# A change to a kernel

A Trainium2 kernel in raw Bass. Each change is traced through the code before it is run; then its result is given, and at the end why.

## The inputs

From the reference program:

~~~python
kernel_name = 'mk_seq_postln_d1_jaxref_r8_254fb9'
_drawn_inputs = setup_inputs
def setup_inputs(seed: int=0):
    np.random.seed(seed)
    _w = jnp.asarray
    def _L0_attn_setup():
        import jax, jax.numpy as jnp
        import numpy as np
        NUM_HEADS = 16
        HIDDEN = 128
        HEAD = HIDDEN // NUM_HEADS
        key = jax.random.key(seed)
        k1, k2 = jax.random.split(key)
        embeddings = jax.random.normal(k1, (4, 256, HIDDEN), dtype=jnp.float32)
        w_qkv = jax.random.normal(k2, (HIDDEN, 3 * HIDDEN), dtype=jnp.float32) * (1.0 / np.sqrt(HIDDEN))
        return {'embeddings': embeddings, 'w_qkv': w_qkv}
    _L0_attn_in = _L0_attn_setup()
    def _L0_ffn_setup():
        import jax, jax.numpy as jnp
        import numpy as np
        B, S, D = (2, 64, 128)
        E, K, I = (16, 8, 128)
        I_SH = 128
        ROUTE_SCALE = 2.826
        key = jax.random.key(seed)
        ks = jax.random.split(key, 8)
        s = 0.02
        return {'x': jax.random.normal(ks[0], (B, S, D), dtype=jnp.float32), 'gate_w': jax.random.normal(ks[1], (E, D), dtype=jnp.float32) * s, 'expert_bias': jnp.zeros((E,), dtype=jnp.float32), 'w_gate': jax.random.normal(ks[2], (E, I, D), dtype=jnp.float32) * s, 'w_up': jax.random.normal(ks[3], (E, I, D), dtype=jnp.float32) * s, 'w_down': jax.random.normal(ks[4], (E, D, I), dtype=jnp.float32) * s, 'shared_gate_w': jax.random.normal(ks[5], (I_SH, D), dtype=jnp.float32) * s, 'shared_up_w': jax.random.normal(ks[6], (I_SH, D), dtype=jnp.float32) * s, 'shared_down_w': jax.random.normal(ks[7], (D, I_SH), dtype=jnp.float32) * s}
    _L0_ffn_in = _L0_ffn_setup()
    _d = {'L0_attn_embeddings': _L0_attn_in['embeddings'], 'L0_attn_w_qkv': _L0_attn_in['w_qkv'], 'L0_ffn_gate_w': _L0_ffn_in['gate_w'], 'L0_ffn_expert_bias': _L0_ffn_in['expert_bias'], 'L0_ffn_w_gate': _L0_ffn_in['w_gate'], 'L0_ffn_w_up': _L0_ffn_in['w_up'], 'L0_ffn_w_down': _L0_ffn_in['w_down'], 'L0_ffn_shared_gate_w': _L0_ffn_in['shared_gate_w'], 'L0_ffn_shared_up_w': _L0_ffn_in['shared_up_w'], 'L0_ffn_shared_down_w': _L0_ffn_in['shared_down_w']}
    _x0 = _d['L0_attn_embeddings']
    _d['L0_attn_embeddings'] = jax.random.normal(jax.random.fold_in(jax.random.key(seed), 1), (8, 512, 128), dtype=_x0.dtype)
    del _x0
    return _d
def setup_inputs(seed=0):
    import zlib
    import numpy as np
    out = dict(_drawn_inputs(seed))
    spreads = {'L0_ffn_expert_bias': (0.0, 0.8)}
    factors = {'L0_ffn_gate_w': 8.0,
     'L0_ffn_w_gate': 8.0,
     'L0_ffn_w_up': 8.0,
     'L0_ffn_w_down': 8.0,
     'L0_ffn_shared_gate_w': 8.0,
     'L0_ffn_shared_up_w': 8.0,
     'L0_ffn_shared_down_w': 8.0}
    for name, (base, spread) in spreads.items():
        noise = np.random.default_rng([zlib.crc32(name.encode()), seed]).standard_normal(out[name].shape)
        drawn = base * np.exp(spread * noise) if base else spread * noise
        out[name] = jnp.asarray(drawn.astype(out[name].dtype))
    for name, factor in factors.items():
        out[name] = (out[name] * factor).astype(out[name].dtype)
    return out
~~~

## The kernel

This version passes the check below. Parts that the changes do not touch are left out, as marked.

~~~python
import math
from contextlib import ExitStack
import concourse.bass as bass
from concourse import mybir
F32 = mybir.dt.float32
F32R = mybir.dt.float32r
ALU = mybir.AluOpType
ACT = mybir.ActivationFunctionType
AX_X = mybir.AxisListType.X
P = 128
BATCHES, SEQ, HIDDEN = 8, 512, 128
HEADS, HEAD = 16, 8
TILES = SEQ // P
GROUP = 4
GROUPS = HEADS // GROUP
UNITS = BATCHES * GROUPS
PAIR = 2
ROWS = 32
SHIFT_ROW = 3 * HEAD
AHEAD = 2
UNIT = TILES * GROUP
SCORES = GROUPS * UNIT
TURN = 56
SCORE_SLOT = [i % 3 if i < TURN else (TURN - i) % 3 for i in range(SCORES)]
BANKS = 4
WINDOW = 3
WEIGH_AFTER = [11, 14, 20, 23, 26, 29, 32, 35, 41, 44, 47, 50, 56, 59, 62, SCORES + 2]
MAX_AFTER = [2, 20, 32, 50]
QK_AFTER = [5, 8]
V_AFTER = 17
CONTEXT_AFTER = [38, 53]
# ... lines 32 to 52 left out
USES = bank_uses()
BANK = {use: n % BANKS for n, use in enumerate(USES)}
# ... lines 55 to 67 left out
def bank_user_before(use, first, last, ahead=False):
    n = USES.index(use) - BANKS
    while n >= 0 and not used_in(USES[n], first, last, ahead):
        n -= BANKS
    if n >= 0:
        return USES[n], 0
    if ahead:
        return None
    n += len(USES)
    while not used_in(USES[n], False, False, first):
        n -= BANKS
    return USES[n], 1
V_COLUMN = [j * ROWS // PAIR for j in range(PAIR)]
EXPERTS, TOP_K = 16, 8
NETS = EXPERTS + 1
ROUTE_SCALE = 2.826
EPS = 1e-5
STRUCK = -3e38
DMA = 16
ATT_SCALE = 1.0 / math.sqrt(HIDDEN)
def slot_user_before(i):
    j = i - 1
    while SCORE_SLOT[j % SCORES] != SCORE_SLOT[i]:
        j -= 1
    return j
def q_head_tile(i):
    return (i + 2) % GROUP, i // GROUP % TILES
def slot_loads(times):
    return DMA * 2 * times
def build(nc, x, xT, w_qkv, w_nets, w_downs, gate_wT, expert_bias, out):
    q_rows = nc.dram_tensor("q_rows", [HEADS, ROWS, SEQ], F32).ap()
    k_rows = nc.dram_tensor("k_rows", [HEADS, ROWS, SEQ], F32).ap()
    shift_rows = nc.dram_tensor("shift_rows", [2, GROUP * TILES, P], F32).ap()
    combine_rows = nc.dram_tensor("combine_rows", [EXPERTS, SEQ], F32).ap()
    x_tiles = x.rearrange("b (t p) d -> p (b t) d", p=P)
    out_tiles = out.rearrange("b (t p) d -> p (b t) d", p=P)
    with ExitStack() as whole:
        def keep(name, shape, dt=F32):
            return whole.enter_context(nc.sbuf_tensor(name, shape, dt))
        stream = keep("stream", [P, BATCHES * TILES, HIDDEN])
        nets_high = keep("nets_high", [P, NETS, 2, P], F32R)
        nets_low = keep("nets_low", [P, NETS, 2, P], F32R)
# ... lines 110 to 116 left out
class RouteState:
    def __init__(self, nc, ctx, combine_rows):
        def sb(name, shape, dt=F32):
            return ctx.enter_context(nc.sbuf_tensor(name, shape, dt))
        def sem(name):
            return ctx.enter_context(nc.semaphore(name))
        self.combine_rows = combine_rows
        self.x1 = sb("x1", [P, TILES, HIDDEN])
        self.x1T = sb("x1T", [P, SEQ])
        self.x1T_high = sb("x1T_high", [P, SEQ], F32R)
# ... lines 127 to 168 left out
class ContextState:
    def __init__(self, nc, ctx):
        self.context_T = ctx.enter_context(nc.sbuf_tensor("context_T", [P, PAIR, SEQ], F32))
        self.inverse = ctx.enter_context(nc.sbuf_tensor("inverse", [P, PAIR, TILES, GROUP], F32))
        self.context = ctx.enter_context(nc.sbuf_tensor("context", [P, TILES, PAIR, GROUP, HEAD], F32))
        self.ps_turned = ctx.enter_context(nc.psum_tensor("ps_turned", [P, SEQ], F32))
        self.copied = ctx.enter_context(nc.semaphore("context_copied"))
        self.turned = ctx.enter_context(nc.semaphore("context_turned"))
        self.ready = ctx.enter_context(nc.semaphore("context_ready"))
        self.added = ctx.enter_context(nc.semaphore("context_added"))
def turn_context(pe, c, ident, pair, odd, dst):
    pe.wait_ge(c.copied, pair + 1)
    for t in range(TILES):
        last = pe.transpose(dst[:, t * P:(t + 1) * P], c.context_T[:, odd, t * P:(t + 1) * P], ident[:])
    last.then_inc(c.turned, 1)
def normalise_context(dve, c, pair, wait_added, src):
# ... lines 185 to 196 left out
def add_context(pool, c, stream, pair, b, second):
    pool.wait_ge(c.ready, pair + 1)
    n = PAIR * GROUP * HEAD
    cols = stream[:, bass.ds(b * TILES, TILES), second * n:(second + 1) * n]
    pool.tensor_tensor(cols, cols, c.context[:].rearrange("p t j h e -> p t (j h e)"),
                       ALU.add).then_inc(c.added, 1)
def take_moments(dve, r, tile, i):
    for t in range(TILES):
        dve.bn_stats(r.stats[:, i, t, :], tile(t))
    dve.drain()
    for t in range(TILES):
        last = dve.bn_aggr(r.moments[:, i, t, :], r.stats[:, i, t, :])
    last.then_inc(r.moments_ready[i], 1)
def take_scale(pool, r, b, i):
    pool.wait_ge(r.moments_ready[i], b + 1)
    pool.tensor_tensor(r.shifted[:, i, :], r.moments[:, i, :, 1], r.epsilon[:], ALU.add
                       ).then_inc(r.shifted_ready[i], 1)
    pool.wait_ge(r.shifted_ready[i], b + 1)
    pool.tensor_tensor(r.scale[:, i, :], r.shifted[:, i, :], r.minus_half[:], ALU.pow
                       ).then_inc(r.scale_ready[i], 1)
def normalise(dve, r, dst, tile, b, i, done):
    dve.wait_ge(r.scale_ready[i], b + 1)
    for t in range(TILES):
        last = dve.tensor_scalar(dst[:, t, :], tile(t), r.moments[:, i, t, 0:1], r.scale[:, i, t:t + 1],
                                 ALU.subtract, ALU.mult)
    last.then_inc(done, 1)
def stream_tile(stream, b):
    return lambda t: stream[:, bass.ds(b * TILES + t, 1), :].rearrange("p o d -> p (o d)")
def normalise_stream(dve, r, stream, b, first):
    if not first:
        dve.wait_ge(r.x1_turned, b)
        dve.wait_ge(r.x1_kept, b)
    normalise(dve, r, r.x1, stream_tile(stream, b), b, 0, r.x1_ready)
def keep_x1(pool, r, stream, b):
    pool.wait_ge(r.x1_ready, b + 1)
    pool.tensor_tensor(stream[:, bass.ds(b * TILES, TILES), :], r.x1[:],
                       r.ones[:].rearrange("p (t d) -> p t d", t=TILES), ALU.mult).then_inc(r.x1_kept, 1)
def turn_x1(pe, r, ident, dst, b):
    pe.wait_ge(r.x1_ready, b + 1)
    for t in range(TILES):
        last = pe.transpose(dst[:, t * P:(t + 1) * P], r.x1[:, t, :], ident[:])
    last.then_inc(r.x1_turned, 1)
def copy_x1T(act, r, src, b, first):
    act.wait_ge(r.x1_turned, b + 1)
    if not first:
        act.wait_ge(r.x1T_split, b)
        act.wait_ge(r.gates_ready, b)
    act.copy(r.x1T[:], src[:]).then_inc(r.x1T_ready, 1)
def round_x1T(act, r):
    act.copy(r.x1T_high[:], r.x1T[:]).then_inc(r.x1T_highs, 1)
def split_x1T(dve, r, b):
    dve.wait_ge(r.x1T_highs, b + 1)
    dve.tensor_tensor(r.x1T_low[:], r.x1T[:], r.x1T_high[:].bitcast(F32), ALU.subtract
                      ).then_inc(r.x1T_split, 1)
def gate(pe, r, dst, b):
    pe.wait_ge(r.x1T_ready, b + 1)
    for t in range(TILES):
        last = pe.matmul(dst[:, t * EXPERTS:(t + 1) * EXPERTS], r.x1T[:, t * P:(t + 1) * P],
                         r.gate_w[:], start=True, stop=True)
    last.then_inc(r.gates_ready, 1)
def decay_gates(act, r, src, b):
    act.wait_ge(r.gates_ready, b + 1)
    act.activation(r.decay[:].rearrange("p t e -> p (t e)"), src[:, 0:TILES * EXPERTS], ACT.Exp,
                   scale=-1.0).then_inc(r.decayed, 1)
def select_experts(dve, r, b, part):
# ... lines 262 to 277 left out
    if part == 2:
# ... lines 279 to 286 left out
        dve.scalar_tensor_tensor(out=r.combine[:], in0=r.picked[:], scalar=ROUTE_SCALE,
                                 in1=r.inverse[:].unsqueeze(2).to_broadcast([P, TILES, EXPERTS]),
                                 op0=ALU.mult, op1=ALU.mult).then_inc(r.combine_ready, 1)
def turn_combine(pe, r, ident, dst, b):
    pe.wait_ge(r.combine_ready, b + 1)
    for t in range(TILES):
        last = pe.transpose(dst[0:EXPERTS, t * P:(t + 1) * P], r.combine[:, t, :], ident[:])
    last.then_inc(r.combine_turned, 1)
def copy_combine(act, r, src, b, first):
    act.wait_ge(r.combine_turned, b + 1)
    if not first:
        for loaded in r.weights_loaded:
            act.wait_ge(loaded, DMA * b)
    act.copy(r.combine_T[:], src[0:EXPERTS, :]).then_inc(r.combine_copied, 1)
def write_combine(sp, r, b):
    sp.wait_ge(r.combine_copied, b + 1)
    sp.dma_start(r.combine_rows, r.combine_T[:]).then_inc(r.combine_written, DMA)
    sp.wait_ge(r.combine_written, DMA * (b + 1))
def load_weights(sp, r, i):
    sp.dma_start(r.weights[:, 4 * i:4 * i + 4, :],
                 r.combine_rows[4 * i:4 * i + 4, :].unsqueeze(0).to_broadcast([P, 4, SEQ])
                 ).then_inc(r.weights_loaded[i], DMA)
def attention(nc, r, c, stream, nets_high, nets_low, nets_down, ident, x_tiles, xT, w_qkv,
              w_nets, w_downs, gate_wT, expert_bias, q_rows, k_rows, shift_rows):
    with ExitStack() as ctx:
        def sb(name, shape, dt=F32):
            return ctx.enter_context(nc.sbuf_tensor(name, shape, dt))
        def psum(name, shape):
            return ctx.enter_context(nc.psum_tensor(name, shape, F32))
        def sem(name):
            return ctx.enter_context(nc.semaphore(name))
        q_aug = sb("q_aug", [P, GROUPS, SEQ], F32R)
        k_aug = sb("k_aug", [P, GROUPS, SEQ], F32R)
        v_ones = sb("v_ones", [P, GROUPS, TILES, GROUP, 32])
        probs = sb("probs", [P, TILES, GROUP, SEQ])
        xT_sb = sb("xT_sb", [P, SEQ])
        w_sb = sb("w_sb", [P, 3 * HIDDEN])
        qk_raw = sb("qk_raw", [P, 2, SEQ])
        qk_high = sb("qk_high", [P, 2, SEQ], F32R)
        qk_low = sb("qk_low", [P, 2, SEQ], F32R)
        v_stage = sb("v_stage", [P, TILES, HIDDEN])
        maxima = sb("maxima", [P, 2, GROUP * TILES])
        shift_raw = sb("shift_raw", [GROUP * TILES, P])
        shift = sb("shift", [GROUP * TILES, 2, P], F32R)
        net_raw = sb("net_raw", [P, 2 * P])
        ps_bank = [psum(f"ps_bank{i}", [P, SEQ]) for i in range(BANKS - 1)] + [c.ps_turned]
        ps_k = [psum(f"ps_k{i}", [P, SEQ]) for i in range(3)]
        ps_ctx = psum("ps_ctx", [P, SEQ])
        def bank(*use):
            return ps_bank[BANK[use]]
        xT_loaded = sem("xT_loaded")
        w_loaded = sem("w_loaded")
        stream_loaded = sem("stream_loaded")
        pads_set = sem("pads_set")
        v_pads_set = sem("v_pads_set")
        pads_written = sem("pads_written")
# ... lines 343 to 359 left out
        shift_written = sem("shift_written")
        shift_loaded = sem("shift_loaded")
# ... lines 362 to 369 left out
        def _(sp):
            def load_xT(column):
                sp.dma_start(xT_sb[:], xT[:, bass.ds(column, SEQ)]).then_inc(xT_loaded, DMA)
            def load_slot(g):
                sp.dma_start(k_aug[:, g, :].bitcast(F32),
                             k_rows[g * GROUP:(g + 1) * GROUP].rearrange("h r s -> (h r) s")
                             ).then_inc(slot_loaded[g], DMA)
                sp.dma_start(q_aug[:, g, :].bitcast(F32),
                             q_rows[g * GROUP:(g + 1) * GROUP].rearrange("h r s -> (h r) s")
                             ).then_inc(slot_loaded[g], DMA)
            def write_rows(b):
                def write(rows, part, i, r):
                    sp.dma_start(rows[:, r * HEAD:(r + 1) * HEAD, :], part[:, i, :].bitcast(F32)
                                 ).then_inc(rows_written, DMA)
                sp.wait_ge(qk_highs, 2 * b + 1)
                write(q_rows, qk_high, 0, 0)
                write(q_rows, qk_high, 0, 2)
                sp.wait_ge(qk_split, 2 * b + 1)
                write(q_rows, qk_low, 0, 1)
                sp.wait_ge(qk_highs, 2 * b + 2)
                write(k_rows, qk_high, 1, 0)
                write(k_rows, qk_high, 1, 1)
                sp.wait_ge(qk_split, 2 * b + 2)
                write(k_rows, qk_low, 1, 2)
            def spread_shift(u, g):
                sp.wait_ge(shift_split, u + 1)
                sp.dma_start(shift_rows.rearrange("c m q -> m c q"),
                             shift[:].bitcast(F32)).then_inc(shift_written, DMA)
                sp.wait_ge(shift_written, DMA * (u + 1))
                for h in range(GROUP):
                    r = h * ROWS + SHIFT_ROW
                    sp.dma_start(q_aug[r:r + 2, g, :].bitcast(F32),
                                 shift_rows[:, h * TILES:(h + 1) * TILES, :].rearrange("c t q -> c (t q)")
                                 ).then_inc(shift_loaded, DMA)
            def body(b, first=False, last=False):
                for g in range(GROUPS):
                    u = GROUPS * b + g
                    if g == 0 and not last:
                        column = (b + 1) * SEQ
                        if not first:
                            column = sp.snap(column)
                        sp.wait_ge(v_projected, b + 1)
                        load_xT(column)
                    if not last or g == 0:
                        if not (first and g == 0):
                            sp.wait_ge(scores_k, UNIT * u)
                        if g > 0:
                            sp.wait_ge(rows_written, 6 * DMA * (b + 2))
                        load_slot((g + 3) % GROUPS)
                    if not last or g < GROUPS - 1:
                        spread_shift(u + 1, (g + 1) % GROUPS)
                    if g == 0 and not last:
                        sp.wait_ge(slot_loaded[3], slot_loads(b + 1))
                        write_rows(b + 1)
            load_xT(0)
            sp.dma_start(w_sb[:], w_qkv).then_inc(w_loaded, DMA)
            sp.wait_ge(pads_set, 2)
            sp.dma_start(q_rows[:, SHIFT_ROW:ROWS, :], q_aug[:, 0, :].bitcast(F32)).then_inc(pads_written, DMA)
            sp.dma_start(k_rows[:, SHIFT_ROW:ROWS, :], k_aug[:, 0, :].bitcast(F32)).then_inc(pads_written, DMA)
            write_rows(0)
            sp.wait_ge(pads_written, 2 * DMA)
# ... lines 431 to 451 left out
        def _(pool):
            def place_v(u, g):
                at = V_COLUMN[g % PAIR]
                pool.tensor_tensor(v_ones[:, g, :, :, at:at + HEAD],
                                   v_stage[:, :, g * GROUP * HEAD:(g + 1) * GROUP * HEAD]
                                   .rearrange("p t (h e) -> p t h e", h=GROUP),
                                   r.ones[:, 0:HIDDEN].rearrange("p (t h e) -> p t h e", t=TILES, h=GROUP),
                                   ALU.mult).then_inc(v_placed, 1)
            def split_shift(u):
                pool.wait_ge(shift_staged, u + 1)
                pool.wait_ge(shift_written, DMA * u)
                pool.tensor_tensor(shift[:, 0, :], shift_raw[:], r.ones[0:GROUP * TILES, 0:P], ALU.mult
                                   ).then_inc(shift_high, 1)
                pool.wait_ge(shift_high, u + 1)
                pool.tensor_tensor(shift[:, 1, :], shift_raw[:], shift[:, 0, :].bitcast(F32), ALU.subtract
                                   ).then_inc(shift_split, 1)
            def split_qk(b, i):
                pool.wait_ge(qk_staged, 2 * b + i + 1)
                pool.wait_ge(rows_written, 6 * DMA * b)
                pool.tensor_tensor(qk_high[:, i, :], qk_raw[:, i, :], r.ones[:], ALU.mult
                                   ).then_inc(qk_highs, 1)
                pool.wait_ge(qk_highs, 2 * b + i + 1)
                pool.tensor_tensor(qk_low[:, i, :], qk_raw[:, i, :], qk_high[:, i, :].bitcast(F32), ALU.subtract
                                   ).then_inc(qk_split, 1)
            def load_net(e):
                pool.dma_start(net_raw[:], w_nets[:, bass.ds(e * 2 * P, 2 * P)]).then_inc(net_loaded, DMA)
            def split_net(e):
                high = nets_high[:, bass.ds(e, 1), :, :].rearrange("p a b c -> p (a b c)")
                low = nets_low[:, bass.ds(e, 1), :, :].rearrange("p a b c -> p (a b c)")
                pool.wait_ge(net_loaded, DMA * (e + 1))
                pool.tensor_tensor(high, net_raw[:], r.ones[:, 0:2 * P], ALU.mult).then_inc(net_high, 1)
                pool.wait_ge(net_high, e + 1)
                pool.tensor_tensor(low, net_raw[:], high.bitcast(F32), ALU.subtract).then_inc(net_split, 1)
                pool.wait_ge(net_split, e + 1)
            def body(b, first=False, last=False):
                for g in range(GROUPS):
                    u = GROUPS * b + g
                    if not (last and g == GROUPS - 1):
                        split_shift(u + 1)
                    if not (first and g == 0) and not (last and g > 0):
                        pool.wait_ge(context_step, 4 * u)
                        pool.wait_ge(v_staged, b + 1 if g == 0 else b + 2)
                        place_v(u + 3, (g + 3) % GROUPS)
                    if g == 0 and not last:
                        split_qk(b + 1, 0)
                        split_qk(b + 1, 1)
                    if last and g == 2:
                        take_scale(pool, r, 0, 0)
                        keep_x1(pool, r, stream, 0)
                    if g == 2 and not first:
                        add_context(pool, c, stream, 2 * b - 1, b - 1, 1)
                    if g == 3:
                        add_context(pool, c, stream, 2 * b, b, 0)
                    if first and g > 0:
                        split_net(g - 1)
                        load_net(g)
                    elif not first and not last and g in (1, 3):
                        split_net(2 * b + 1 + g // 2)
                        load_net(2 * b + 2 + g // 2)
                    elif last and g < 2:
                        split_net(NETS - 2 + g)
                        if g == 0:
                            load_net(NETS - 1)
# ... lines 515 to 538 left out
        def _(act):
            def copy_context(pair, odd, first):
                act.wait_ge(context_step, 4 * PAIR * (pair + 1))
                if not first:
                    act.wait_ge(c.turned, pair - 1)
                act.copy(c.context_T[:, odd, :], ps_ctx[:]).then_inc(c.copied, 1)
            def stage_shift(u, src):
                act.wait_ge(maxima_turned, u + 1)
                act.wait_ge(shift_split, u)
                act.copy(shift_raw[:], src[0:GROUP * TILES, 0:P]).then_inc(shift_staged, 1)
            def first_shift(src):
                act.wait_ge(maxima_turned, 1)
                act.copy(shift_raw[:], src[0:GROUP * TILES, 0:P]).then_inc(shift_staged, 1)
                act.copy(shift[:, 0, :], src[0:GROUP * TILES, 0:P]).then_inc(shift_high, 1)
            def stage_qk(b, i, src):
                act.wait_ge(qk_projected, 2 * b + i + 1)
                act.wait_ge(qk_split, 2 * (b - 1) + i + 1)
                act.copy(qk_raw[:, i, :], src[:]).then_inc(qk_staged, 1)
            def first_qk(i, src):
                act.wait_ge(qk_projected, i + 1)
                act.copy(qk_raw[:, i, :], src[:]).then_inc(qk_staged, 1)
                act.copy(qk_high[:, i, :], src[:]).then_inc(qk_highs, 1)
            def stage_v(b, src, first):
                act.wait_ge(v_projected, b + 1)
                if not first:
                    act.wait_ge(v_placed, GROUPS * b)
                act.copy(v_stage[:].rearrange("p t d -> p (t d)"), src[:]).then_inc(v_staged, 1)
            def body(b, first=False, last=False):
                for g in range(GROUPS):
                    u = GROUPS * b + g
                    for t in range(TILES):
                        for h in range(GROUP):
                            i = UNIT * g + 4 * t + h
                            if h == 0 and not (first and g == 0):
                                act.wait_ge(context_step, TILES * (u - 1) + t + 1)
                            act.wait_ge(scores_k, SCORES * b + i + 1)
                            act.activation(probs[:, t, h, :], ps_k[SCORE_SLOT[i]][:], ACT.Exp,
                                           scale=ATT_SCALE).then_inc(exp_done, 1)
                            if i == 2 and not first:
                                copy_context(2 * b - 1, 1, False)
                            if i == 35:
                                copy_context(2 * b, 0, first)
                            if i == QK_AFTER[0] and not last:
                                stage_qk(b + 1, 0, bank("qk", 0))
                            if i == QK_AFTER[1] and not last:
                                stage_qk(b + 1, 1, bank("qk", 1))
                            if i == V_AFTER and not last:
                                stage_v(b + 1, bank("v", 0), False)
                            if i == MAX_AFTER[g] and not (last and g == GROUPS - 1):
                                stage_shift(u + 1, bank("max", g))
                            if i == X1_AFTER and last:
                                copy_x1T(act, r, bank("x1", 0), 0, True)
                            if i == X1_AFTER + 1 and last:
                                act.wait_ge(r.x1T_ready, 1)
                                round_x1T(act, r)
                            if i == GATE_AFTER and last:
                                decay_gates(act, r, bank("gate", 0), 0)
                            if i == COMBINE_AFTER and last:
                                copy_combine(act, r, bank("combine", 0), 0, True)
            first_qk(0, c.ps_turned)
            first_qk(1, ps_ctx)
            stage_v(0, ps_k[0], True)
            first_shift(bank("max", GROUPS - 1))
            body(0, first=True)
            with act.Fori(1, BATCHES - 1) as b:
                body(b)
            body(BATCHES - 1, last=True)
            copy_context(2 * BATCHES - 1, 1, False)
        @block.vector
        def _(dve):
            def take_maximum(u, b, i, parity, wait_turned):
                if wait_turned:
                    dve.wait_ge(maxima_turned, u - 1)
                dve.wait_ge(scores_q, SCORES * b + i + 1)
                h, t = q_head_tile(i)
                dve.tensor_reduce(maxima[:, parity, TILES * h + t:TILES * h + t + 1],
                                  bank("q", (i - UNIT * AHEAD) % SCORES)[:],
                                  AX_X, ALU.max).then_inc(scores_q_used, 1)
            def first_shift_low():
                dve.wait_ge(shift_high, 1)
                dve.tensor_tensor(shift[:, 1, :], shift_raw[:],
                                  shift[:, 0, :].bitcast(F32), ALU.subtract).then_inc(shift_split, 1)
            def first_qk_low(i):
                dve.wait_ge(qk_highs, i + 1)
                dve.tensor_tensor(qk_low[:, i, :], qk_raw[:, i, :], qk_high[:, i, :].bitcast(F32),
                                  ALU.subtract).then_inc(qk_split, 1)
            def body(b, first=False, last=False):
                for g in range(GROUPS):
                    u = GROUPS * b + g
                    maxima_of_next = not last or g < AHEAD
                    for i in range(UNIT):
                        if maxima_of_next:
                            take_maximum(u + AHEAD, b, UNIT * (g + AHEAD) + i, g % 2, i == 0)
                        at = UNIT * g + i
                        if at == 32 and last:
                            take_moments(dve, r, stream_tile(stream, 0), 0)
                            normalise_stream(dve, r, stream, 0, True)
                        if at == CONTEXT_AFTER[0] and not first:
                            normalise_context(dve, c, 2 * b - 1, True, bank("context", 0))
                        if at == CONTEXT_AFTER[1]:
                            normalise_context(dve, c, 2 * b, not first, bank("context", 1))
                        if at == X1_AFTER + 1 and last:
                            split_x1T(dve, r, 0)
                        if at == GATE_AFTER + 1 and last:
                            for part in range(3):
                                select_experts(dve, r, 0, part)
            dve.memset(k_aug[:, 0, :].bitcast(F32), -1.0).then_inc(pads_set, 1)
            dve.memset(q_aug[:, 0, :].bitcast(F32), 0.0).then_inc(pads_set, 1)
            first_qk_low(0)
            first_qk_low(1)
            for u in range(AHEAD):
                for i in range(UNIT):
                    take_maximum(u, 0, UNIT * u + i, u, False)
                if u == 0:
                    first_shift_low()
            body(0, first=True)
            with dve.Fori(1, BATCHES - 1) as b:
                body(b)
            body(BATCHES - 1, last=True)
        @block.tensor
        def _(pe):
            def score_q(i):
                g = i // UNIT
                h, t = q_head_tile(i)
                rows = slice(h * ROWS, (h + 1) * ROWS)
                return pe.matmul(bank("q", (i - UNIT * AHEAD) % SCORES)[:], q_aug[rows, g, t * P:(t + 1) * P],
                                 k_aug[rows, g, :], start=True, stop=True).then_inc(scores_q, 1)
            def score_k(i):
                g, t, h = i // UNIT, i // 4 % 4, i % 4
                rows = slice(h * ROWS, (h + 1) * ROWS)
                return pe.matmul(ps_k[SCORE_SLOT[i]][:], k_aug[rows, g, t * P:(t + 1) * P], q_aug[rows, g, :],
                                 start=True, stop=True).then_inc(scores_k, 1)
            def weigh_values(u, g, t, pairs_before):
                pe.wait_ge(exp_done, UNIT * u + GROUP * (t + 1))
                opens = t == 0 and g % PAIR == 0
                closes = t == TILES - 1 and g % PAIR == PAIR - 1
                if t == 0:
                    pe.wait_ge(v_placed, u + 1)
                    if opens and pairs_before is not None:
                        pe.wait_ge(c.copied, pairs_before)
                for h in range(GROUP):
                    last = pe.matmul(ps_ctx[32 * h:32 * (h + 1), :], v_ones[:, g, t, h, :],
                                     probs[:, t, h, :], start=opens, stop=closes)
                last.then_inc(context_step, 1)
            def wait_bank(use, b, first=False, last=False, ahead=False):
                user = bank_user_before(use, first, last, ahead)
                if user is None:
                    return
                (what, n), ago = user
                b = b - ago
                if what == "q":
                    pe.wait_ge(scores_q_used, SCORES * b + n + UNIT * AHEAD + 1)
                if what == "max":
                    pe.wait_ge(shift_staged, GROUPS * b + n + 2)
                if what == "context":
                    pe.wait_ge(c.ready, 2 * b + n)
                if what == "qk":
                    pe.wait_ge(qk_staged, 2 * (b + 1) + n + 1)
                if what == "v":
                    pe.wait_ge(v_staged, b + 2)
                if what == "x1":
                    pe.wait_ge(r.x1T_ready, 1)
                if what == "gate":
                    pe.wait_ge(r.decayed, 1)
                if what == "combine":
                    pe.wait_ge(r.combine_copied, 1)
            def turn_maxima(u, parity, dst):
                pe.wait_ge(scores_q_used, UNIT * (u + 1))
                pe.transpose(dst[0:GROUP * TILES, 0:P], maxima[:, parity, :], ident[:]
                             ).then_inc(maxima_turned, 1)
            def project_qk(i, dst):
                pe.matmul(dst[:], w_sb[:, i * HIDDEN:(i + 1) * HIDDEN], xT_sb[:],
                          start=True, stop=True).then_inc(qk_projected, 1)
            def project_v(dst):
                for t in range(TILES):
                    last = pe.matmul(dst[:, t * P:(t + 1) * P], xT_sb[:, t * P:(t + 1) * P],
                                     w_sb[:, 2 * HIDDEN:3 * HIDDEN], start=True, stop=True)
                last.then_inc(v_projected, 1)
            def body(b, first=False, last=False):
                for g in range(GROUPS):
                    u = GROUPS * b + g
                    maxima_of_next = not last or g < AHEAD
                    g_next = (g + AHEAD) % GROUPS
                    for i in range(UNIT * g, UNIT * (g + 1)):
                        if i == UNIT * g:
                            pe.wait_ge(shift_loaded, GROUP * DMA * (u + 1))
                        before = slot_user_before(i)
                        if not first or before >= 0:
                            pe.wait_ge(exp_done, SCORES * b + before + 1)
                        score_k(i)
                        if maxima_of_next:
                            if i == UNIT * g:
                                pe.wait_ge(slot_loaded[g_next], slot_loads(b + 1 + (g + AHEAD) // GROUPS))
                            wait_bank(("q", i), b, first, last)
                            score_q((i + UNIT * AHEAD) % SCORES)
                        if i in QK_AFTER and not last:
                            part = QK_AFTER.index(i)
                            wait_bank(("qk", part), b, first, last)
                            pe.wait_ge(xT_loaded, DMA * (b + 2))
                            project_qk(part, bank("qk", part))
                        if i == V_AFTER and not last:
                            wait_bank(("v", 0), b, first, last)
                            project_v(bank("v", 0))
                        if i == X1_AFTER and last:
                            wait_bank(("x1", 0), b, first, last)
                            turn_x1(pe, r, ident, bank("x1", 0), 0)
                        if i == CONTEXT_AFTER[0] and not first:
                            wait_bank(("context", 0), b, first, last)
                            turn_context(pe, c, ident, 2 * b - 1, 1, bank("context", 0))
                        if i == CONTEXT_AFTER[1]:
                            wait_bank(("context", 1), b, first, last)
                            turn_context(pe, c, ident, 2 * b, 0, bank("context", 1))
                        if i == GATE_AFTER and last:
                            wait_bank(("gate", 0), b, first, last)
                            pe.wait_ge(r.consts_loaded, 2 * DMA)
                            gate(pe, r, bank("gate", 0), 0)
                        if i == COMBINE_AFTER and last:
                            wait_bank(("combine", 0), b, first, last)
                            turn_combine(pe, r, ident, bank("combine", 0), 0)
                        if i + SCORES == WEIGH_AFTER[-1] and not first:
                            weigh_values(GROUPS * b - 1, GROUPS - 1, TILES - 1, None)
                        if i in WEIGH_AFTER:
                            of, t = divmod(WEIGH_AFTER.index(i), TILES)
                            weigh_values(GROUPS * b + of, of, t, None if first and of < PAIR else 2 * b + of // PAIR)
                        if i == MAX_AFTER[g] and not (last and g == GROUPS - 1):
                            wait_bank(("max", g), b, first, last)
                            turn_maxima(u + 1, (g + 1) % 2, bank("max", g))
            pe.wait_ge(xT_loaded, DMA)
            pe.wait_ge(w_loaded, DMA)
            project_qk(0, c.ps_turned)
            project_qk(1, ps_ctx)
            project_v(ps_k[0])
            for u in range(AHEAD):
                pe.wait_ge(slot_loaded[u], slot_loads(1))
                for i in range(UNIT * u, UNIT * (u + 1)):
                    wait_bank(("q", i + UNIT * AHEAD), -1, ahead=True)
                    score_q(i)
                    if i == UNIT + 2:
                        wait_bank(("max", GROUPS - 1), -1, ahead=True)
                        pe.wait_ge(ident_set, 1)
                        turn_maxima(0, 0, bank("max", GROUPS - 1))
            body(0, first=True)
            with pe.Fori(1, BATCHES - 1) as b:
                body(b)
            body(BATCHES - 1, last=True)
            weigh_values(UNITS - 1, GROUPS - 1, TILES - 1, None)
def feed_forward(nc, r, c, stream, nets_high, nets_low, nets_down, ident, out_tiles):
    STEPS = NETS + 1
    LAG = 4
    UP_RING = 3
    RING = 6
    LAST = NETS - 1
    def before(s, ring):
        n = s - ring
        while n < 0 and n + STEPS > LAST:
            n -= ring
        return (0, n) if n >= 0 else (-1, n + STEPS)
    with ExitStack() as ctx:
        def sb(name, shape, dt=F32):
            return ctx.enter_context(nc.sbuf_tensor(name, shape, dt))
        def psum(name, shape):
            return ctx.enter_context(nc.psum_tensor(name, shape, F32))
        def sem(name):
            return ctx.enter_context(nc.semaphore(name))
        silu = sb("silu", [P, UP_RING, SEQ])
        gated = sb("gated", [P, UP_RING, SEQ])
        hidden = sb("hidden", [P, RING, SEQ])
        yT = sb("yT", [P, SEQ])
        y_sum = sb("y_sum", [P, TILES, HIDDEN])
        result = sb("result", [P, TILES, HIDDEN])
        ps_gate = [psum("ps_gate0", [P, SEQ]), psum("ps_gate1", [P, SEQ])]
        ps_up = [psum(f"ps_up{i}", [P, SEQ]) for i in range(UP_RING)]
        ps_y = psum("ps_y", [P, SEQ])
        ps_route = psum("ps_route", [P, SEQ])
        ps_out = c.ps_turned
        gate_ready = sem("gate_ready")
        up_ready = sem("up_ready")
        silu_done = sem("silu_done")
        gated_done = sem("gated_done")
        hidden_done = sem("hidden_done")
        down_done = sem("down_done")
        y_copied = sem("y_copied")
        y_turned = sem("y_turned")
        y_summed = sem("y_summed")
        result_ready = sem("result_ready")
        stored = sem("stored")
        block = ctx.enter_context(nc.Block())
        LN_IN, TURN_X1, COPY_X1T, GATE, ROUTE, TURN_COMBINE, COPY_COMBINE = 1, 5, 5, 6, 7, 14, 14
        COPY_Y, TURN_Y, SUM_Y, LN_OUT = 3, 5, 6, 13
        @block.sync
        def _(sp):
            def store(b):
                tile = b * TILES if isinstance(b, int) else sp.snap(b * TILES)
                sp.wait_ge(result_ready, b + 1)
                sp.dma_start(out_tiles[:, bass.ds(tile, TILES), :], result[:]).then_inc(stored, DMA)
            def body(b, first=False, last=False):
                if not first:
                    store(b - 1)
                if not last:
                    write_combine(sp, r, b + 1)
                    for i in range(4):
                        sp.wait_ge(hidden_done, EXPERTS * b + 4 * (i + 1))
                        load_weights(sp, r, i)
            body(0, first=True)
            with sp.Fori(1, BATCHES - 1) as b:
                body(b)
            body(BATCHES - 1, last=True)
            store(BATCHES - 1)
            sp.wait_ge(stored, DMA * BATCHES)
        @block.gpsimd
        def _(pool):
            def body(b, first=False, last=False):
                for s in range(STEPS):
                    if 1 <= s <= LAST:
                        e = s - 1
                        if e % 4 == 0:
                            pool.wait_ge(r.weights_loaded[e // 4], DMA * (b + 1))
                        pool.wait_ge(gated_done, NETS * b + s + 1)
                        db, n = before(s, RING)
                        if not (first and db < 0):
                            pool.wait_ge(down_done, NETS * (b + db) + n + 1)
                        pool.tensor_tensor(hidden[:, s % RING, :], gated[:, s % UP_RING, :], r.weights[:, e, :],
                                           ALU.mult).then_inc(hidden_done, 1)
                    if s == LN_IN and not last:
                        take_scale(pool, r, b + 1, 0)
                    if s == LN_IN + 2 and not last:
                        keep_x1(pool, r, stream, b + 1)
                    if s == SUM_Y + 1 and not first:
                        take_scale(pool, r, b - 1, 1)
            add_context(pool, c, stream, 2 * BATCHES - 1, BATCHES - 1, 1)
            body(0, first=True)
            with pool.Fori(1, BATCHES - 1) as b:
                body(b)
            body(BATCHES - 1, last=True)
            take_scale(pool, r, BATCHES - 1, 1)
        @block.scalar
        def _(act):
            def copy_y(b):
                act.wait_ge(down_done, NETS * (b + 1))
                act.copy(yT[:], ps_y[:]).then_inc(y_copied, 1)
            def body(b, first=False, last=False):
                for s in range(STEPS):
                    if s <= LAST:
                        act.wait_ge(gate_ready, NETS * b + s + 1)
                        db, n = before(s, UP_RING)
                        if not (first and db < 0):
                            act.wait_ge(gated_done, NETS * (b + db) + n + 1)
                        act.activation(silu[:, s % UP_RING, :], ps_gate[s % 2][:], ACT.Silu).then_inc(silu_done, 1)
                    if s == STEPS - 1 and not last:
                        act.wait_ge(up_ready, NETS * (b + 1))
                        if not first:
                            act.wait_ge(stored, DMA * b)
                        round_x1T(act, r)
                    if s == COPY_Y and not first:
                        copy_y(b - 1)
                    if s == COPY_X1T and not last:
                        copy_x1T(act, r, ps_route, b + 1, False)
                    if s == COPY_COMBINE and not last:
                        copy_combine(act, r, ps_route, b + 1, False)
                    if s == GATE + 1 and not last:
                        decay_gates(act, r, ps_route, b + 1)
            body(0, first=True)
            with act.Fori(1, BATCHES - 1) as b:
                body(b)
            body(BATCHES - 1, last=True)
            copy_y(BATCHES - 1)
        @block.vector
        def _(dve):
            def sum_y(b):
                dve.wait_ge(y_turned, b + 1)
                dve.wait_ge(r.x1_kept, b + 1)
                dve.tensor_tensor(y_sum[:], ps_out[:].rearrange("p (t d) -> p t d", t=TILES),
                                  stream[:, bass.ds(b * TILES, TILES), :], ALU.add).then_inc(y_summed, 1)
                dve.drain()
                take_moments(dve, r, lambda t: y_sum[:, t, :], 1)
            def finish(b):
                normalise(dve, r, result, lambda t: y_sum[:, t, :], b, 1, result_ready)
            def gate_up(b, s, first):
                dve.wait_ge(silu_done, NETS * b + s + 1)
                dve.wait_ge(up_ready, NETS * b + s + 1)
                if s == 0:
                    db, n = before(0, RING)
                    if not first:
                        dve.wait_ge(down_done, NETS * (b + db) + n + 1)
                    dst = hidden[:, 0, :]
                else:
                    db, n = before(s, UP_RING)
                    if n > 0 and not (first and db < 0):
                        dve.wait_ge(hidden_done, EXPERTS * (b + db) + n)
                    dst = gated[:, s % UP_RING, :]
                dve.tensor_tensor(dst, silu[:, s % UP_RING, :], ps_up[s % UP_RING][:], ALU.mult).then_inc(gated_done, 1)
            def body(b, first=False, last=False):
                for s in range(STEPS):
                    if s <= LAST:
                        gate_up(b, s, first)
                    if s == STEPS - 1 and not last:
                        split_x1T(dve, r, b + 1)
                    if s == LN_IN - 1 and not last:
                        take_moments(dve, r, stream_tile(stream, b + 1), 0)
                    if s == LN_IN + 1 and not last:
                        normalise_stream(dve, r, stream, b + 1, False)
                    if s in (ROUTE, ROUTE + 2, ROUTE + 4) and not last:
                        select_experts(dve, r, b + 1, (s - ROUTE) // 2)
                    if s == SUM_Y and not first:
                        sum_y(b - 1)
                    if s == LN_OUT and not first:
                        finish(b - 1)
            normalise_context(dve, c, 2 * BATCHES - 1, True, c.ps_turned)
            body(0, first=True)
            with dve.Fori(1, BATCHES - 1) as b:
                body(b)
            body(BATCHES - 1, last=True)
            sum_y(BATCHES - 1)
            dve.wait_ge(stored, DMA * (BATCHES - 1))
            finish(BATCHES - 1)
        @block.tensor
        def _(pe):
            def gate_up(b, s, first):
                if s == 0:
                    pe.wait_ge(r.x1T_highs, b + 1)
                db, n = before(s, 2)
                if not (first and db < 0):
                    pe.wait_ge(silu_done, NETS * (b + db) + n + 1)
                def low_weights(j, dst):
                    pe.matmul(dst[:], nets_low[:, s, j, :], r.x1T_high[:], start=True, stop=False)
                def high_weights(j, dst, x, stop):
                    return pe.matmul(dst[:], nets_high[:, s, j, :], x[:], start=False, stop=stop)
                ps_g, ps_u = ps_gate[s % 2], ps_up[s % UP_RING]
                low_weights(0, ps_g)
                high_weights(0, ps_g, r.x1T_high, False)
                if s > 0:
                    high_weights(0, ps_g, r.x1T_low, True).then_inc(gate_ready, 1)
                db, n = before(s, UP_RING)
                if not (first and db < 0):
                    pe.wait_ge(gated_done, NETS * (b + db) + n + 1)
                low_weights(1, ps_u)
                high_weights(1, ps_u, r.x1T_high, False)
                if s == 0:
                    pe.wait_ge(r.x1T_split, b + 1)
                    high_weights(0, ps_g, r.x1T_low, True).then_inc(gate_ready, 1)
                high_weights(1, ps_u, r.x1T_low, True).then_inc(up_ready, 1)
            def down(b, n, first):
                if n == 0:
                    pe.wait_ge(gated_done, NETS * b + 1)
                    if not first:
                        pe.wait_ge(y_copied, b)
                else:
                    pe.wait_ge(hidden_done, EXPERTS * b + n)
                pe.matmul(ps_y[:], nets_down[:, n, :], hidden[:, n % RING, :],
                          start=n == 0, stop=n == LAST).then_inc(down_done, 1)
            def turn_y(b):
                pe.wait_ge(y_copied, b + 1)
                for t in range(TILES):
                    last = pe.transpose(ps_out[:, t * P:(t + 1) * P], yT[:, t * P:(t + 1) * P], ident[:])
                last.then_inc(y_turned, 1)
            def body(b, first=False, last=False):
                for s in range(STEPS):
                    if s <= LAST:
                        gate_up(b, s, first)
                    if s >= LAG:
                        down(b, s - LAG, first)
                    elif s < LAG - 1 and not first:
                        down(b - 1, s + STEPS - LAG, False)
                    if s == TURN_X1 and not last:
                        pe.wait_ge(r.combine_copied, b + 1)
                        turn_x1(pe, r, ident, ps_route, b + 1)
                    if s == TURN_Y and not first:
                        turn_y(b - 1)
                    if s == GATE and not last:
                        gate(pe, r, ps_route, b + 1)
                    if s == TURN_COMBINE and not last:
                        turn_combine(pe, r, ident, ps_route, b + 1)
# ... lines 1011 to 1019 left out
def kernel(**inputs):
# ... lines 1021 to 1023 left out
    def array(name):
        return np.asarray(inputs[name])
# ... lines 1026 to 1029 left out
    arrays = {
        "x": x,
        "xT": x.reshape(-1, HIDDEN).T,
        "w_qkv": array("L0_attn_w_qkv"),
        "w_nets": np.stack([gates, ups], axis=2).reshape(P, -1),
# ... lines 1035 to 1040 left out
    args = [nc.dram_tensor(name, a.shape, mybir.dt.from_np(a.dtype), kind="ExternalInput").ap()
            for name, a in arrays.items()]
    out = nc.dram_tensor("out", x.shape, F32, kind="ExternalOutput").ap()
# ... lines 1044 to 1047 left out
~~~

## The check

Each version is built for the chip and then run in the instruction-level simulator with its race detector on. The run must end, and the outputs must be finite and agree with the reference within bounds. A version can fail by a data race, a semaphore race, a deadlock, NaN or inf, wrong values, a read of memory that it has not written, or a refusal by the build. The simulator fills memory that was never written with NaN and refuses most reads of bytes that still belong to an earlier tile.

## Change 1, to the kernel above

~~~diff
--- before.py
+++ after.py
@@ -763,20 +763,34 @@
                         if i == MAX_AFTER[g] and not (last and g == GROUPS - 1):
                             wait_bank(("max", g), b, first, last)
                             turn_maxima(u + 1, (g + 1) % 2, bank("max", g))
+            def busy_with_pads(dst):
+                pe.matmul(dst[:], k_aug[:, 0, 0:P], q_aug[:, 0, :], start=True, stop=True)
+            def busy_with_weights(dst):
+                pe.matmul(dst[:, 0:3 * HIDDEN], w_sb[:, 0:HIDDEN], w_sb[:], start=True, stop=True)
+            def busy_with_rows(g, dst):
+                pe.matmul(dst[:], k_aug[:, g, 0:P], q_aug[:, g, :], start=True, stop=True)
+            pe.wait_ge(pads_set, 2)
+            for n in range(7):
+                busy_with_pads(ps_k[1 + n % 2])
             pe.wait_ge(xT_loaded, DMA)
             pe.wait_ge(w_loaded, DMA)
             project_qk(0, c.ps_turned)
             project_qk(1, ps_ctx)
             project_v(ps_k[0])
+            for n in range(9):
+                busy_with_weights(ps_k[1 + n % 2])
             for u in range(AHEAD):
                 pe.wait_ge(slot_loaded[u], slot_loads(1))
                 for i in range(UNIT * u, UNIT * (u + 1)):
                     wait_bank(("q", i + UNIT * AHEAD), -1, ahead=True)
                     score_q(i)
+                    busy_with_rows(u, ps_k[1 + i % 2])
                     if i == UNIT + 2:
                         wait_bank(("max", GROUPS - 1), -1, ahead=True)
                         pe.wait_ge(ident_set, 1)
                         turn_maxima(0, 0, bank("max", GROUPS - 1))
+            for n in range(4):
+                busy_with_rows(0, ps_k[1 + n % 2])
             body(0, first=True)
             with pe.Fori(1, BATCHES - 1) as b:
                 body(b)
~~~

### Trace

1. The hunk, in order.
   - Three helpers are defined: `busy_with_pads` (reads `k_aug[:, 0, 0:P]`, `q_aug[:, 0, :]`), `busy_with_weights` (reads `w_sb`) and `busy_with_rows(g, dst)` (reads `k_aug[:, g, 0:P]`, `q_aug[:, g, :]`). None increments a semaphore.
   - A new `pe.wait_ge(pads_set, 2)` and seven pad matmuls into `ps_k[1]`/`ps_k[2]` come before the projections.
   - Nine weight matmuls into the same two banks follow `project_v(ps_k[0])`.
   - One `busy_with_rows(u, ps_k[1 + i % 2])` follows each of the 32 prologue `score_q` calls.
   - Four `busy_with_rows(0, ps_k[1 + n % 2])` come after that loop and before `body(0, first=True)`.

2. Operand legality. `k_aug` and `q_aug` are F32R with 128 partitions; the stationary operand is 128 columns and the moving one 512, so the output is 512 fp32, one 2 KiB bank. The weight form is fp32 by fp32, 128 by 384, with 384 output columns of a 512-column bank. All start at partition 0. `score_q` already mixes the same two F32R tensors, and `project_qk` uses `w_sb` as fp32. Nothing here is illegal.

3. `busy_with_pads`: are the bytes written, and who overwrites them? Vector issues `dve.memset(k_aug[:, 0, :]...)` and `dve.memset(q_aug[:, 0, :]...)`, each `.then_inc(pads_set, 1)`, as its first two instructions. The wait for 2 therefore covers both, and it cannot deadlock because Vector waits for nothing first. The next writer of slot 0 is its first slot load, whose call lies in left-out lines 431 to 451. Before those lines, SP runs `write_rows(0)`, which begins with `sp.wait_ge(qk_highs, 1)`. That value comes from `first_qk(0)`, behind `qk_projected >= 1`, which is incremented by `project_qk(0)`, issued after the seven pad matmuls. The Trainium skill (TensorE: Matmul & The Clock Gate) states that matmuls start and complete in program order, so the seven reads are finished before SP passes that wait.

4. `busy_with_weights`: `pe.wait_ge(w_loaded, DMA)` precedes it. The only printed writer of `w_sb` is the single load. `xT_sb` is not touched. This place is clean.

5. PSUM banks. Does any engine read `ps_k[1]` or `ps_k[2]` in the prologue? `stage_v(0, ps_k[0], True)` reads bank object 0, `first_qk` reads `c.ps_turned` and `ps_ctx`, and the maxima read `ps_bank` tensors. Scalar first reads `ps_k[1]` at body i = 1, behind `scores_k >= 2`, so after `score_k(1)` has overwritten it on the same queue with `start=True`. The fillers are K = 128 and occupy every row group, so they are not a second row tile beside a 32-row matmul. No stale value reaches `probs`.

6. `busy_with_rows(u, ...)` within the loop. At u = 0, `slot_loaded[0] >= slot_loads(1)` = 32 means that both DMAs of slot 0 have landed. At u = 1 the same holds for slot 1. Which later writes touch those slots?
   - Slot 1's shift rows are written by `spread_shift(1, 1)` in SP's body g = 0, behind `shift_split >= 2`. That needs `turn_maxima(1, ...)`, issued in PE's body at i = 2, so all u = 1 fillers are earlier in PE order.
   - Slot 0's shift rows need `turn_maxima(0, ...)`, issued at i = 18. The sixteen u = 0 fillers (i = 0 to 15) precede it.

   Every loop filler is ordered.

7. The four trailing fillers read slot 0 again, after `turn_maxima(0, ...)` has been issued. Who may write slot 0 then? PE's body opens with `pe.wait_ge(shift_loaded, GROUP * DMA * (u + 1))`, which is 64 at u = 0. Only `spread_shift` increments `shift_loaded`, four DMAs of 16 per call. The body's first call is `spread_shift(1, 1)`, which needs `shift_split >= 2`, which needs PE to be past that very wait. So the first 64 must come from a call for u = 0, g = 0, in the left-out SP prologue. The printed body of the helper shows what that call writes: `q_aug[r:r + 2, g, :]` with r = 24, 56, 88, 120, in slot 0. The site is unseen, but the wait of 64 in a passing kernel requires the call.

8. When may those four DMAs run? The chain is `turn_maxima(0)` at i = 18, then `maxima_turned` 1, `first_shift` (`shift_staged` 1, `shift_high` 1), `first_shift_low` (`shift_split` 1), the SP write of `shift_rows`, `shift_written` 16, and finally four DMAs into `q_aug`. None of these waits for anything PE issues after i = 18.

9. Does PE wait for them before the trailing fillers? After i = 18, PE's waits are those of `wait_bank(("q", ...), -1, ahead=True)`. A "q" predecessor gives `scores_q_used`; a "max" predecessor gives `shift_staged`. Vector runs `first_shift_low()` before its u = 1 maxima, so `scores_q_used` above 16 does show that the subtraction has been issued, and with it that the DMA chain may have begun. It shows nothing about `shift_written` or `shift_loaded`. The only PE wait on `shift_loaded` is at body i = 0, after all four fillers.

10. The other direction: does SP wait for the fillers? They increment nothing, and the first PE increment after them is `scores_k` in the body, behind the 64. So there is no edge either way between the reads of `q_aug[24:26, 0, :]` and its three sibling row pairs (`q_aug[:, 0, :]` covers all 128 partitions) and the four DMA writes.

11. Could timing separate them? After the subtraction Vector still has sixteen 512-element maxima to do, several microseconds. The DMA chain is two dependent round trips of roughly 2 µs each by the Trainium skill (DMA: Bandwidth & Descriptors). The two are of similar length, and whichever comes first, no semaphore fixes the order. The filler's result is overwritten in `ps_k[1]` and `ps_k[2]`, so no wrong value follows; what is left is the unordered read and write.

12. Weighing. No operand fault, deadlock, semaphore miscount or value change appears: the fillers add no increments, and their PSUM results are replaced before any reader. The four `busy_with_rows(0, ...)` calls after the loop read slot 0's shift rows with only the later `shift_loaded` wait to order them against the `spread_shift` DMAs. That conflict holds on every schedule as a missing order. The forecast is that the race detector reports a data race on `q_aug`, between a TensorE read and a DMA write.

Verdict before the run: it fails with a data race (chance of passing: 6 in 100).

### Result

The version failed with a data race.

~~~text
RaceCondition: Single-core race (core 0)
READ(q_aug) without proper synchronization with prior op WRITE(q_aug) that updates shift_loaded to 16, but this READ only waited on shift_loaded >= 0. The prior op is SDMA packets on HWDGE queue of SP (qSPDynamicHW) engines 0,1 (#24 on engine 0).
Prior Instruction I-85 :  SP DMACopy wait:S[shift_written]>=16 out=[dt.float32@q_aug_set+49152:[[2048, 2], [1, 512]]] in=[dt.float32@shift_rows_set:[[2048, 2], [1, 512]]] queue=qSPDynamicHW mode=Copy oob_is_err=True cce_op=AluOpType.bypass single_packet=False ant_dge_precooked=True  update:S[shift_loaded]+=16
Current Instruction I-2058 :  PE Matmult out=[dt.float32@ps_k1_set:[[512, 128], [1, 512]]] in=[dt.float32r@q_aug_set:[[2048, 128], [1, 512]], dt.float32r@k_aug_set:[[2048, 128], [1, 128]]] start_tensor_calc=True stop_tensor_calc=True tile_size=(128, 128) tile_position=(0, 0) 
~~~

## Trying a fix

Step 10 found this fault: I-2058 is likely one of the four trailing `busy_with_rows(0, ...)` calls, and I-85 is the `spread_shift` DMA into row 24 (49152 / 2048) that raises `shift_loaded` to 16. Reading slot 1 removes the overlap without an earlier wait.

~~~diff
--- before.py
+++ after.py
@@ -791,5 +791,5 @@
                         turn_maxima(0, 0, bank("max", GROUPS - 1))
             for n in range(4):
-                busy_with_rows(0, ps_k[1 + n % 2])
+                busy_with_rows(1, ps_k[1 + n % 2])
             body(0, first=True)
             with pe.Fori(1, BATCHES - 1) as b:
~~~

Slot 1 is loaded by then, because the loop waited for `slot_loaded[1]`. Its shift rows are written by `spread_shift(1, 1)` behind `shift_split >= 2`, which needs `turn_maxima(1, ...)`, issued on the same in-order queue after these fillers. No count or space changes. The remaining risk is a second race that the first report hid, perhaps around the left-out slot loads; the loop's own u = 1 fillers already rely on the same order, so passing is likely. Chance of passing: 90 in 100.

The patched version passed the check.

The run confirms that reading slot 1 ends the reported race, so I-2058 was one of the four trailing calls, and no second fault showed; the patched version was not run on a chip. The patch cures the fault: the four trailing matmuls stay, with the same shapes and no added wait. Calling `busy_with_weights` there would also avoid the shift rows, and a wait for `shift_loaded` of 64 before the four would close the race but hold the fillers back.

## Why change 1 failed

The deciding rule, from message and code: a read that nothing orders before a DMA write of its bytes has to be ordered behind that DMA's completion, for example by a wait for it, by its own engine or by one whose later signal it waits for. Before the change, the first read of slot 0's shift rows after that write was `score_k(0)`, which stands behind the body's wait.

By the code a chip's outputs would not change: the racing access only reads, and `score_k` overwrites its results with `start=True` before Scalar reads them. Only the checker objects; not run on a chip.

The trace in hindsight. Steps 7, 8 and 10 and the finding of step 9 decided it, and they hold. Step 9 is false where it puts "The only PE wait on `shift_loaded`" at body i = 0: the code waits at the start of each g, at i = 0, 16, 32 and 48, all after the four fillers. The patched version bears out step 6 as well: its trailing fillers rely on the order given there for slot 1.

Step 11 is false where it says "The two are of similar length". By the Trainium skill's PSUM formula (VectorE: DVE Perf Modes), sixteen maxima take about 16 × (120 + 512)/0.96 ns, roughly 10.5 µs, against about 4 µs for two DMA round trips; in the run the message names the write as prior. The finding did not rest on it.

Step 7 inferred the SP prologue call, which lies in left-out lines, from the printed wait; the message settles that the write exists. Its count of 0 also confirms step 9: no earlier `shift_loaded` wait covered the read.

To carry over. When filler matmuls are added, list every write, by a DMA or an engine, that may touch their operand bytes at that point. For each, check that an order behind it, such as a wait for it, direct or through a chain of semaphores, stands before the filler and not only at the next real use, or that the write is itself ordered after the filler; otherwise choose other operands or add the wait.
